# A change to a kernel

A Trainium2 kernel in raw Bass. Each change is traced through the code before it is run; then its result is given, and at the end why.

## The inputs

From the reference program:

~~~python
kernel_name = 'mk_adj_resnorm_d4_adj_r2_85d72c'
~~~

The reference program's inputs, by name, type and shape:

~~~text
x: float32 [8, 1024, 128]
adj: float32 [1024, 1024]
L0_gnn_g_w: float32 [257]
L0_gnn_g_b: float32 []
L0_gnn_weight: float32 [128, 128]
L0_gnn_bias: float32 [128]
L1_gnn_w: float32 [128, 128]
L1_gnn_a_src: float32 [128]
L1_gnn_a_dst: float32 [128]
L2_gnn_Theta1: float32 [640, 128]
L2_gnn_bias: float32 [128]
L3_gnn_weight_1: float32 [128, 128, 7]
~~~

## The kernel

This version passes the check below. Parts that the changes do not touch are left out, as marked.

~~~python
from contextlib import ExitStack
import concourse.bass as bass
from concourse import mybir
ALU = mybir.AluOpType
ACT = mybir.ActivationFunctionType
F32 = mybir.dt.float32
F32R = mybir.dt.float32r
BF16 = mybir.dt.bfloat16
U8 = mybir.dt.uint8
P = 128
S = 2
Q4 = 4
# ... lines 13 to 30 left out
):
    B, N, D = x.shape
    NB = N // P
    PAIRS = B // S
# ... lines 35 to 37 left out
    K_CONV = w_conv.shape[2]
# ... lines 39 to 53 left out
    with ctx:
        def sb(name, shape, dt=F32):
            return ctx.enter_context(nc.sbuf_tensor(name, shape, dt))
        def sem(name):
            return ctx.enter_context(nc.semaphore(name))
        def twice(name, cols):
            with ExitStack() as c:
                plain = c.enter_context(nc.sbuf_tensor(f"{name}_plain", [P, cols], F32))
            return plain, sb(name, [P, cols], F32R)
# ... lines 63 to 73 left out
        ident = sb("ident", [P, P])
# ... lines 75 to 77 left out
        w0 = sb("w0", [P, D + 2])
        w1 = sb("w1", [P, D + 2])
# ... lines 80 to 96 stand in the diff
        att_w_t = shift_t[:, 0, :]
        unwanted_plain, unwanted_r = twice("unwanted", N // 2)
        unwanted = unwanted_plain[:].bitcast(BF16)
        e_sd = sb("e_sd", [P, B, NB, 2])
        e_d2 = sb("e_d2", [P, B, NB])
        e_d8 = sb("e_d8", [P, B, NB])
# ... lines 103 to 122 left out
        RING = 5
        ring = ctx.enter_context(nc.psum_tensor("ring", [P, RING, 512], F32))
# ... lines 125 to 130 stand in the diff
            return (r3, r4)[n // 4][:, (n % 4) * N:(n % 4 + 1) * N]
        theta_all = r3[:, 0:K_CHEB * D].rearrange("p (k o) -> p k o", o=D)
        conv_all = r3[:, N:N + K_CONV * D]
# ... lines 134 to 139 left out
        def x_t0(p):
            return (r5[:], r4[:, 0:2 * N], r5[:], r3[:, 2 * N:4 * N])[p].rearrange("p (s n) -> p s n", s=S)
# ... lines 142 to 178 left out
        place, kinds = {}, []
        def unit(kind, *name):
            place[name] = len(kinds)
            kinds.append(kind)
# ... lines 183 to 189 left out
        def unit_at(ib):
            for half in range(2):
                unit("d", "at", ib, half)
        def unit_turn(p, s):
            for half in range(2):
                unit("a", "turn", p, s, half)
        def unit_head(p, s):
            for g in range(3):
                unit("a", "head", p, s, g)
# ... lines 199 to 224 stand in the diff
                unit("d", "row", p, ib)
                if ib == 5:
                    if p == PAIRS - 1:
                        unit("a", "shift", 1)
# ... lines 229 to 265 left out
        for p in range(PAIRS):
# ... lines 267 to 276 left out
            for ib in range(4, NB):
                unit("d", "z", p, ib)
        for q in range(QUADS):
            for ib in range(NB):
                if last_row(q, ib):
                    unit("d", "f", q, ib, 0)
                    unit("d", "f", q, ib, 1)
# ... lines 284 to 289 stand in the diff
        w0_in = sem("w0_in")
        adj_in = [sem(f"adj_in{n}") for n in range(NB)]
        w_r_in = sem("w_r_in")
        mix_in = sem("mix_in")
        att_in = sem("att_in")
        theta_in = sem("theta_in")
        conv_in = sem("conv_in")
        bias_in = sem("bias_in")
        zeroed = sem("zeroed")
        made = sem("made")
# ... lines 300 to 307 left out
        unit_ready = sem("unit_ready")
        freed = {"a": sem("freed_by_scalar"), "d": sem("freed_by_vector")}
# ... lines 310 to 318 stand in the diff
        h_saved = [sem(f"h_saved{b}") for b in range(B)]
        h_in = [sem(f"h_in{s}") for s in range(S)]
        dst_out = [sem(f"dst_out{b}") for b in range(B)]
        dst_in = [sem(f"dst_in{s}") for s in range(S)]
        shift_ready = sem("shift_ready")
        shift_out = [sem(f"shift_out{b}") for b in range(B)]
        shift_in = [sem(f"shift_in{s}") for s in range(S)]
        tile_free = sem("tile_free")
# ... lines 327 to 363 left out
        def _(sp):
# ... lines 365 to 384 left out
            def spread_shift(b):
                sp.wait_ge(shift_out[b], 16)
                sp.dma_start(shift_both(b % S), shift_row[b].partition_broadcast(P)).then_inc(shift_in[b % S], 16)
            def next_batch(b):
                sp.wait_ge(leaky_done, NB * (b - S + 1))
                spread_shift(b)
                sp.wait_ge(tile_free, NB * (b - S + 1))
                sp.wait_ge(h_saved[b], 16)
                sp.dma_start(h_ext[:, b % S, :, 0:D], h_kept[b]).then_inc(h_in[b % S], 16)
            for s in range(S):
                for half in range(2):
                    sl = slice(half * NB // 2, (half + 1) * NB // 2)
                    sp.dma_start(pair_of(0)[:, sl, s, :], x_v[s][:, sl, :]).then_inc(x0_in[s][half], 16)
# ... lines 398 to 410 stand in the diff
            spread_dst(1)
            keep_h(2)
# ... lines 413 to 436 left out
            shift_to_row(4)
            next_batch(3)
# ... lines 439 to 444 stand in the diff
                if n == 2:
                    sp.wait_ge(plain_in[0], 16)
                    sp.wait_ge(plain_lo_in[0], 16)
                sp.wait_ge(plain_saved[n % 2], 32 * (n // 2 + 1))
                sp.dma_start(at_lo[:, :, n * P:(n + 1) * P].bitcast(F32), plain_cols[1, n]).then_inc(plain_lo_in[n], 16)
# ... lines 450 to 455 stand in the diff
                sp.dma_start(at_lo[:, :, ib * P:(ib + 1) * P].bitcast(F32), at_cols[1, ib]).then_inc(at_in[ib], 16)
            for k in range(2):
                sp.wait_ge(sq_saved[k], 32 * NB)
            for ib in range(NB):
                sp.wait_ge(unit_ready, place["ut", PAIRS - 1, ib // 4, S - 1] + 1)
                sp.dma_start(at_hi[:, :, ib * P:(ib + 1) * P].bitcast(F32), sq_cols[0, ib]).then_inc(at_in[ib], 16)
                sp.dma_start(at_lo[:, :, ib * P:(ib + 1) * P].bitcast(F32), sq_cols[1, ib]).then_inc(at_in[ib], 16)
            def store(q, b0, b1, part=(0, Q4), n=0):
                sp.wait_ge(normed, q * NB + b1 + n)
                for s in range(*part):
                    sp.dma_start(out_v[Q4 * q + s][:, b0:b1, :], xq[q][:, b0:b1, s, :]).then_inc(stored, 16)
# ... lines 467 to 473 left out
        def _(pe):
            begun = [0]
            def bank(*name):
                u = place[name]
                if u >= RING:
                    pe.wait_ge(freed[kinds[u - RING]], order[u - RING])
                return u % RING
            def ready(ins, *name):
                assert begun[0] == place[name], (name, begun[0])
                begun[0] += 1
                ins.then_inc(unit_ready, 1)
# ... lines 485 to 498 left out
            def transposes_adj(ib):
                pe.wait_ge(adj_in[ib], 16)
                for half in range(2):
                    b = bank("at", ib, half)
                    for k in range(4):
                        jb = half * 4 + k
                        last = nc.tensor.transpose(ring[:, b, k * P:(k + 1) * P],
                                                   staged(ib)[:, jb * P:(jb + 1) * P], ident[:])
                    ready(last, "at", ib, half)
            def values(p, batches=range(S)):
                for s in batches:
                    pe.wait_ge(freed["a"], order[place["x", p, s, 1]])
                    for g, (b0, n) in enumerate(GROUPS):
                        b = bank("v", p, s, g)
                        for k in range(n):
# ... lines 514 to 540 stand in the diff
                    pe.wait_ge(freed["d"], order[place["at", ib, 1]])
                b = bank("row", p, ib)
                for jb in range(NB):
                    if ib == 0 and jb % 3 == 0:
                        pe.wait_ge(freed["d"], order[place["v", p, S - 1, jb // 3]])
                    for n, (a, v) in enumerate(((at_hi, v_hi), (at_hi, v_lo), (at_lo, v_hi))):
# ... lines 547 to 560 stand in the diff
                    b = bank("turn", p, s, half)
                    for k in range(4):
                        last = nc.tensor.transpose(ring[:, b, k * P:(k + 1) * P],
                                                   pair_of(p)[:, half * 4 + k, s, :], ident[:])
                    ready(last, "turn", p, s, half)
            def heads(p, s):
                pe.wait_ge(freed["a"], order[place["turn", p, s, 1]])
# ... lines 568 to 573 left out
            def turn_dst(b):
                pe.wait_ge(freed["a"], order[place["head", b // S, b % S, 2]])
# ... lines 576 to 662 left out
            def conv_products_x(p, ib):
# ... lines 664 to 666 left out
                for s in range(S):
                    for n, (lo, w) in enumerate(((0, 0), (1, 0), (0, 1))):
                        nc.tensor.matmul(ring[:, b, s * 2 * D:(s + 1) * 2 * D], x_tt(ib // 2, lo)[:, ib % 2, s, :],
                                         w3_parts[w][:, 0:2 * D], start=(s == 0 and n == 0), stop=False,
                                         skip_group_check=True)
            def conv_products_u(p, ib):
# ... lines 673 to 675 left out
                for s in range(S):
                    for n, (lo, w) in enumerate(((0, 0), (1, 0), (0, 1))):
                        last = nc.tensor.matmul(ring[:, b, s * 2 * D:(s + 1) * 2 * D],
                                                u_tt(s, lo)[:, (ib % 4) * P:(ib % 4 + 1) * P],
                                                w3_parts[w][:, 2 * D:4 * D], start=False, stop=(n == 2),
                                                skip_group_check=True)
# ... lines 682 to 702 left out
            pe.wait_ge(made, 1)
            for s in range(S):
# ... lines 705 to 707 left out
                warm(3)
# ... lines 709 to 764 stand in the diff
                    transposes_x(p + 1, 1)
# ... lines 766 to 785 left out
            for p in range(PAIRS):
                more = p + 1 < PAIRS
# ... lines 788 to 832 left out
        def _(act):
# ... lines 834 to 839 stand in the diff
                    nc.scalar.activation(x_t0(p)[:, s, half * HALF:(half + 1) * HALF], ring[:, u % RING, :], ACT.Copy,
                                         accum_out=x_sum[:, s, half:half + 1]).then_inc(freed["a"], 1)
            def value_high(p, batches=range(S)):
                for s in batches:
                    for g, (b0, n) in enumerate(GROUPS):
                        u = place["v", p, s, g]
                        act.wait_ge(unit_ready, u + 1)
                        nc.scalar.activation(v_hi[:, b0:b0 + n, s, :], v_view(u % RING, n)[:, :, 0:D], ACT.Copy,
                                             scale=w_r[:, 0:1]).then_inc(v_hi_done, 1)
            def copy_small(to, n, *name):
# ... lines 850 to 858 stand in the diff
                    act.wait_ge(unit_ready, u + 1)
                    nc.scalar.activation(at_hi[:, 4 * half:4 * half + 4, ib * P:(ib + 1) * P],
                                         ring[:, u % RING, :].rearrange("p (k c) -> p k c", k=4),
                                         ACT.Copy).then_inc(hi_done, 1)
            def norm0(p, half):
                act.wait_ge(nm0_ready, 2 * p + half + 1)
                for ib in range(4 * half, 4 * half + 4):
                    for s in range(S):
                        blk = pair_of(p)[:, ib, s, :]
                        last = nc.scalar.activation(blk, blk, ACT.Identity, bias=nm0[:, ib, s:s + 1],
                                                    scale=rs0[:, ib, s:s + 1])
# ... lines 870 to 878 left out
            def copy_heads(p, s):
# ... lines 880 to 882 left out
                for g, (b0, n) in enumerate(GROUPS):
                    u = place["head", p, s, g]
                    act.wait_ge(unit_ready, u + 1)
                    src = v_view(u % RING, n)
                    to = h_ext[:, s, b0:b0 + n, 0:D] if p == 0 else h_stage[:, b0:b0 + n, :]
# ... lines 888 to 906 left out
            def norm1(b):
                p, s = b // S, b % S
                act.wait_ge(nm1_ready, b + 1)
                for ib in range(NB):
                    blk = pair_of(p)[:, ib, s, :]
                    last = nc.scalar.activation(blk, blk, ACT.Identity, bias=nm1[:, s, ib:ib + 1],
                                                scale=rs1[:, s, ib:ib + 1])
# ... lines 914 to 934 left out
            def norm2(p, half):
                act.wait_ge(nm2_ready, 2 * p + half + 1)
                for ib in range(4 * half, 4 * half + 4):
                    for s in range(S):
                        blk = pair_of(p)[:, ib, s, :]
                        last = nc.scalar.activation(blk, blk, ACT.Identity, bias=nm2[:, ib, s:s + 1],
                                                    scale=rs2[:, ib, s:s + 1])
# ... lines 942 to 952 left out
            def t3_high(p, t):
                u = place["t3", p, t]
                act.wait_ge(unit_ready, u + 1)
                nc.scalar.activation(x_tt(t, 0).rearrange("p k s d -> p (k s d)"), ring[:, u % RING, :],
                                     ACT.Copy).then_inc(t3_hi_done, 1)
            def w3_high():
                act.wait_ge(w3_ready, 1)
                nc.scalar.activation(w3_parts[0], w3[:].rearrange("p k d -> p (k d)"), ACT.Copy).then_inc(w3_hi_done, 1)
            def conv_high(p, ib):
                u = place["z", p, ib]
                act.wait_ge(unit_ready, u + 1)
                nc.scalar.activation(zq(p // 2, 0)[:, ib, 2 * (p % 2):2 * (p % 2) + 2, :],
                                     ring[:, u % RING, :].rearrange("p (s c) -> p s c", s=S)[:, :, 0:D],
                                     ACT.Copy).then_inc(zq_hi_done, 1)
            col = g_w.rearrange("(n a) -> n a", a=1)
            act.dma_start(w0[:, D:D + 1], col[D:2 * D, :]).then_inc(w0_in, 16)
# ... lines 969 to 974 stand in the diff
                    act.wait_ge(w_r_in, 16)
                value_high(0, (s,))
# ... lines 977 to 983 stand in the diff
                    act.wait_ge(freed["a"], order[u])
                    act.sem_inc(wt_done, 1)
                if ib == 4:
                    copy_small(w1[:, D:D + 2], 2, "wsd")
                    act.wait_ge(freed["a"], order[place["wsd",]])
# ... lines 989 to 991 left out
            for p in range(1, PAIRS):
                value_high(p)
                if p == 1:
                    norm0(0, 0)
# ... lines 996 to 1002 stand in the diff
                copy_turn(p - 1, 0)
# ... lines 1004 to 1043 left out
            for p in range(PAIRS):
                more = p + 1 < PAIRS
# ... lines 1046 to 1052 stand in the diff
                    expo(base + 2)
                for ib in range(NB):
                    high(p, 0, ib)
                if more:
                    for t in HOP_TILES[0]:
                        expo(base + t)
                for ib in range(NB):
                    high(p, 1, ib)
                    if p == 0 and ib == 1:
# ... lines 1062 to 1067 stand in the diff
                if more:
                    norm1(S * p + S)
# ... lines 1070 to 1092 left out
            act.dma_start(out_v[B - 1][:, NB - 1:NB, :], xq[QUADS - 1][:, NB - 1:NB, Q4 - 1, :]).then_inc(stored, 16)
        @block.vector
        def _(dve):
            count = [0]
            def link(ins):
                count[0] += 1
                ins.then_inc(step, 1)
                dve.wait_ge(step, count[0])
            def value_low(p):
                for s in range(S):
                    for g, (b0, n) in enumerate(GROUPS):
                        u = place["v", p, s, g]
                        src = v_view(u % RING, n)
                        dve.wait_ge(v_hi_done, p * 2 * 3 + s * 3 + g + 1)
# ... lines 1107 to 1113 stand in the diff
            def at_low(ib):
                for half in range(2):
                    dve.wait_ge(hi_done, 2 * ib + half + 1)
                    sl = (slice(None), slice(4 * half, 4 * half + 4), slice(ib * P, (ib + 1) * P))
                    nc.vector.tensor_tensor(at_lo[sl], ring[:, place["at", ib, half] % RING, :].rearrange("p (k c) -> p k c", k=4),
                                            at_hi[sl].bitcast(F32), ALU.subtract).then_inc(freed["d"], 1)
# ... lines 1120 to 1147 stand in the diff
                if p > 0 and ib % 4 == 0:
                    dve.wait_ge(nm0_ready, 2 * (p - 1) + ib // 4 + 1)
# ... lines 1150 to 1155 stand in the diff
                    nc.vector.tensor_scalar(e_d2[:, b, :], e_sd[:, b, :, 1], SLOPE, None, ALU.mult)
                    nc.vector.tensor_scalar(e_d8[:, b, :], e_sd[:, b, :, 1], 1.0 - SLOPE, None, ALU.mult)
                for ib in range(b0, b1):
                    count[0] += 1
                    nc.vector.tensor_tensor_reduce(unwanted, mask_n[:, ib, :], dst_bc(b % S), 1.0, 3 * FAR,
                                                   ALU.add, ALU.max, top[:, ib:ib + 1]).then_inc(step, 1)
                    dve.wait_ge(step, count[0])
                if b1 < NB:
                    return
                src = e_sd[:, b, :, 0]
                link(nc.vector.tensor_tensor(z_t[:], src, top[:], ALU.add))
                link(nc.vector.scalar_tensor_tensor(out=m_t[:], in0=z_t[:], scalar=SLOPE, in1=z_t[:],
                                                    op0=ALU.mult, op1=ALU.max))
                nc.vector.tensor_tensor(shift[:, b, 0, :], src, m_t[:], ALU.subtract)
                nc.vector.scalar_tensor_tensor(out=shift[:, b, 1, :], in0=src, scalar=SLOPE, in1=m_t[:],
                                               op0=ALU.mult, op1=ALU.subtract).then_inc(shift_ready, 1)
# ... lines 1172 to 1182 left out
            def attended(b):
                p, s = b // S, b % S
                dve.wait_ge(tile_free, NB * (b + 1))
                for k0, (b0, n) in enumerate(GROUPS):
                    src = att[:, k0, 0:n * (D + 1)].rearrange("p (k c) -> p k c", c=D + 1)
# ... lines 1188 to 1207 left out
            def block_low(jb):
                dve.wait_ge(block_hi_done, jb + 1)
                nc.vector.tensor_tensor(block_lo(jb), block_in(jb), block_hi(jb).bitcast(F32),
                                        ALU.subtract).then_inc(block_lo_done, 1)
            def square_low(u):
                dve.wait_ge(sq_hi_done, u + 1)
                nc.vector.tensor_tensor(square_out(u, 1), ring[:, place["sq", u] % RING, :],
                                        square_out(u, 0).bitcast(F32), ALU.subtract).then_inc(freed["d"], 1)
            def low(p, k, ib):
# ... lines 1217 to 1220 left out
                nc.vector.tensor_tensor(z(k, 1)[:, ib, :], ring[:, u % RING, 0:S * D], z(k, 0)[:, ib, :].bitcast(F32),
                                        ALU.subtract).then_inc(freed["d"], 1)
            def chebyshev(p, ib):
                u = place["h", p, 1, ib]
# ... lines 1225 to 1231 stand in the diff
                for s in range(S):
                    last = nc.vector.bn_stats(stats[:, ib % 2, s, :], pair_of(p)[:, ib, s, :])
                link(last)
# ... lines 1235 to 1239 left out
            def x_low(p):
                dve.wait_ge(x_hi_done, p + 1)
                nc.vector.tensor_tensor(x_split(1), pair_of(p), x_split(0).bitcast(F32), ALU.subtract).then_inc(x_lo_done, 1)
            def u_low(p, half, s):
                dve.wait_ge(u_hi_done, 2 * S * p + S * half + s + 1)
                nc.vector.tensor_tensor(u_tt(s, 1), ring[:, place["ut", p, half, s] % RING, :], u_tt(s, 0).bitcast(F32),
                                        ALU.subtract).then_inc(freed["d"], 1)
# ... lines 1247 to 1251 left out
            def w3_low():
                for b in range(B - S, B):
                    dve.wait_ge(dst_out[b], 16)
                    dve.wait_ge(shift_out[b], 16)
                dve.wait_ge(w3_hi_done, 1)
                nc.vector.tensor_tensor(w3_parts[1], w3[:].rearrange("p k d -> p (k d)"), w3_parts[0].bitcast(F32),
                                        ALU.subtract).then_inc(w3_lo_done, 1)
            def conv_low(p, ib):
                u = place["z", p, ib]
                sl = (slice(None), ib, slice(2 * (p % 2), 2 * (p % 2) + 2), slice(None))
                src = ring[:, u % RING, :].rearrange("p (s c) -> p s c", s=S)
# ... lines 1263 to 1287 left out
            def cheb_weights():
# ... lines 1289 to 1293 left out
                nc.vector.tensor_scalar(w2[:, 0, :], w2[:, 0, :], 2.0, None, ALU.mult).then_inc(w2_ready, 1)
            def conv_weights():
                dve.wait_ge(conv_in, 16)
                cv = conv_all.rearrange("p (o k) -> p k o", k=K_CONV)
                nc.vector.tensor_copy(w3[:, 1, :], cv[:, 0, :])
                for k, to in ((1, 3), (2, 0), (3, 2)):
                    last = nc.vector.tensor_tensor(w3[:, to, :], cv[:, k, :], cv[:, k + 3, :], ALU.add)
# ... lines 1301 to 1333 stand in the diff
                else:
                    maximum(S + 1, 0, 2)
                    block_low(0)
                relation(p, 6)
# ... lines 1338 to 1370 left out
            dve.wait_ge(bias_in, 16)
            for p in range(PAIRS):
                more = p + 1 < PAIRS
# ... lines 1374 to 1376 left out
                if more:
                    for t in HOP_TILES[0]:
# ... lines 1379 to 1385 stand in the diff
                    if more:
                        for t in HOP_TILES.get(ib + 1, ()):
                            scores(base + t)
# ... lines 1389 to 1394 stand in the diff
                        attended_stats(S * p + S + 1)
                    chebyshev(p, ib)
# ... lines 1397 to 1428 left out
        def _(pool):
            count = [0]
            tt = pool.tensor_tensor
            def link(ins):
                count[0] += 1
                ins.then_inc(pool_step, 1)
                pool.wait_ge(pool_step, count[0])
# ... lines 1436 to 1492 left out
            def save_square(u):
                jb, half = u // 2, u % 2
                pool.wait_ge(freed["d"], order[place["sq", u]])
                for k in range(2):
                    pool.dma_start(sq_kept[k, jb, :, half * HALF:(half + 1) * HALF],
                                   square_out(u, k).bitcast(F32)).then_inc(sq_saved[u % 2], 16)
            def weigh(p):
# ... lines 1500 to 1508 stand in the diff
            pool.affine_select(out=ident[:], in_=ident[:], compare_op=ALU.not_equal, fill=1.0,
# ... lines 1510 to 1521 stand in the diff
            for p in range(PAIRS):
# ... lines 1523 to 1531 left out
                if p == PAIRS - 2:
                    pool.wait_ge(unit_ready, place["row", p, NB - 1] + 1)
                    load_block(0)
            pool.wait_ge(unit_ready, place["row", PAIRS - 1, NB - 1] + 1)
# ... lines 1536 to 1585 left out
~~~

## The check

Each version is built for the chip and then run in the instruction-level simulator with its race detector on. The run must end, and the outputs must be finite and agree with the reference within bounds. A version can fail by a data race, a semaphore race, a deadlock, NaN or inf, wrong values, a read of memory that it has not written, or a refusal by the build. The simulator fills memory that was never written with NaN and refuses most reads of bytes that still belong to an earlier tile.

## Change 1, to the kernel above

~~~diff
--- before.py
+++ after.py
@@ -80,17 +80,17 @@
         a_sd = sb("a_sd", [P, 2])
         w_r = sb("w_r", [P, 1])
         gb = sb("gb", [P, 1])
-        g_i = sb("g_i", [P, 1])
         bias0 = sb("bias0", [P, D])
-        bias2 = sb("bias2", [P, D])
         w2 = sb("w2", [P, 3, D])
-        w3 = sb("w3", [P, 4, D])
-        s_j = sb("s_j", [P, NB, S, 1])
+        w3_plain, w3_r = twice("w3", 4 * D)
+        w3 = w3_plain[:].rearrange("p (k d) -> p k d", k=4)
+        s_ij = sb("s_ij", [P, NB, S, 2])
         x_sum = sb("x_sum", [P, S, 2])
-        u_sb = sb("u_sb", [P, S])
-        mix = sb("mix", [P, S, D])
-        row = sb("row", [P, S, D])
-        y_t = row
+        row_plain, row_r = twice("row", S * D)
+        y_t = row_plain[:].rearrange("p (s d) -> p s d", s=S)
+        lhs = sb("lhs", [P, S, 3, 32])
+        fac_plain, fac_r = twice("fac_n", NB * 32)
+        flags = sb("flags", [P, 2])
         turned, turned_r = twice("turned", 4 * P)
         dst_t = turned[:, 0:S * P].rearrange("p (s c) -> p s c", s=S)
         shift_t = turned[:, S * P:2 * S * P].rearrange("p (s c) -> p s c", s=S)
@@ -125,6 +125,14 @@
         att = ctx.enter_context(nc.psum_tensor("att", [P, 3, 512], F32))
         GROUPS = [(0, 3), (3, 3), (6, 2)]
         TILES = 4
+        RANKS, PLACES = 9, 3 * 32
+        fac_n = fac_plain[:].rearrange("p (n c) -> p n c", n=NB)
+        fac_nr = fac_r[:].rearrange("p (n c) -> p n c", n=NB)
+        fac_t = w3_r[0:PLACES, 0:3 * P].rearrange("p (g c) -> p g c", g=3)
+        rhs = row_plain[0:PLACES, :]
+        rhs_r = row_r[0:PLACES, :]
+        bias2 = lhs[:].rearrange("p s g c -> p (s g c)")[:, 0:D]
+        lhs_rows = lhs[:, :, :, 0:RANKS].rearrange("p s g (a b) -> p s g a b", b=3)
         def pair_of(p):
             return xq[p // 2][:, :, 2 * (p % 2):2 * (p % 2) + 2, :]
         def staged(n):
@@ -199,26 +207,21 @@
         for s in range(S):
             unit_x(0, s)
             unit_v(0, (s,))
-        unit("d", "mix", 0)
         for ib in range(4):
             unit_at(ib)
-        for ib in range(0, NB, 2):
+        for ib in range(NB):
             unit("d", "row", 0, ib)
-            unit("d", "row", 0, ib + 1)
-            if ib == 0:
+            if ib == 2:
                 unit("a", "wt")
-                unit_at(4)
-            if ib == 2:
+            if ib == 3:
                 unit("a", "wsd")
-                unit_at(5)
-                unit_at(6)
-            if ib == 4:
-                unit_at(7)
+            if 2 <= ib < 6:
+                unit_at(ib + 2)
+            if ib == 5:
                 unit_x(1, 0)
         unit_x(1, 1)
         for p in range(1, PAIRS):
             unit_v(p)
-            unit("d", "mix", p)
             if p > 1:
                 unit("a", "dst", S * p - S - 1)
             for ib in range(NB):
@@ -284,6 +287,7 @@
                 else:
                     unit("d", "f", q, ib)
         order = [kinds[:u + 1].count(kinds[u]) for u in range(len(kinds))]
+        PARTS = (1, 1, 2, 2)
         HOP_TILES = {0: (3, 4), 1: (5, 6), 2: (7,), 4: (8, 9), 5: (10, 11), 6: (12, 13), 7: (14, 15)}
         x0_in = [[sem(f"x0_in{s}{half}") for half in range(2)] for s in range(S)]
         x_in = [sem(f"x_in{p}") for p in range(PAIRS)]
@@ -310,9 +314,17 @@
         v_hi_done = sem("v_hi_done")
         z_ready = sem("z_ready")
         u_ready = sem("u_ready")
-        u_copied = sem("u_copied")
+        prepared = sem("prepared")
+        flagged = sem("flagged")
+        bias_made = sem("bias_made")
+        fac_made = sem("fac_made")
+        fac_turned = sem("fac_turned")
+        fac_done = sem("fac_done")
+        lhs_begun = sem("lhs_begun")
+        lhs_made = sem("lhs_made")
         sum_ready = sem("sum_ready")
-        sum_done = sem("sum_done")
+        rhs_hi_done = sem("rhs_hi_done")
+        rhs_done = sem("rhs_done")
         mv0_ready = sem("mv0_ready")
         nm0_ready = sem("nm0_ready")
         norm0_done = sem("norm0_done")
@@ -398,13 +410,11 @@
             sp.wait_ge(x0_in[1][0], 16)
             for n in range(NB):
                 sp.dma_start(staged(n), adj_v[n]).then_inc(adj_in[n], 16)
-            sp.dma_start(bias2[:], b_cheb.partition_broadcast(P)).then_inc(bias_in, 16)
             for p in range(1, PAIRS):
                 load_x(p)
             sp.wait_ge(mask_made, NB)
             sp.wait_ge(unit_ready, place["row", 0, NB - 1] + 1)
             sp.dma_start(theta_all, theta.rearrange("(k f) o -> f k o", f=D)).then_inc(theta_in, 16)
-            sp.dma_start(conv_all, w_conv.rearrange("i o k -> i (o k)")).then_inc(conv_in, 16)
             dst_to_row(0)
             spread_dst(0)
             dst_to_row(1)
@@ -439,6 +449,8 @@
             spread_dst(7)
             shift_to_row(5)
             shift_to_row(6)
+            sp.wait_ge(sum_ready, PAIRS)
+            sp.dma_start(bias2, b_cheb.partition_broadcast(P)).then_inc(bias_in, 16)
             sp.wait_ge(at_saved, 32 * NB)
             for n in range(NB):
                 sp.wait_ge(unit_ready, place["sq", 2 * NB - 2 + n // 4] + 1)
@@ -450,6 +462,8 @@
             shift_to_row(7)
             for b in range(2 * S, B):
                 next_batch(b)
+            sp.wait_ge(tile_free, NB * B)
+            sp.dma_start(conv_all, w_conv.rearrange("i o k -> i (o k)")).then_inc(conv_in, 16)
             for ib in range(NB):
                 sp.wait_ge(unit_ready, place["h", PAIRS - 1, 1, ib] + 1)
                 sp.dma_start(at_hi[:, :, ib * P:(ib + 1) * P].bitcast(F32), at_cols[0, ib]).then_inc(at_in[ib], 16)
@@ -514,27 +528,33 @@
                             last = nc.tensor.matmul(v_view(b, n)[:, k, :], x_t0(p)[:, s, (b0 + k) * P:(b0 + k + 1) * P],
                                                     w0[:], start=True, stop=True)
                         ready(last, "v", p, s, g)
-            def input_sums(p):
-                b = bank("mix", p)
-                pe.wait_ge(freed["a"], order[place["x", p, S - 1, 1]])
-                for s in range(S):
-                    for half in range(2):
-                        last = nc.tensor.matmul(ring[:, b, s * D:(s + 1) * D],
-                                                x_sum[:, s, half:half + 1].to_broadcast([P, P]), w0[:, 0:D],
-                                                start=(half == 0), stop=(half == 1))
-                ready(last, "mix", p)
+            def turn_factors(p):
+                pe.wait_ge(fac_made, p + 1)
+                if p > 0:
+                    pe.wait_ge(fac_done, p)
+                for g in range(3):
+                    n = min(3, NB - 3 * g) * 32
+                    last = nc.tensor.transpose(att[0:n, 2, g * P:(g + 1) * P],
+                                               fac_plain[:, 3 * g * 32:3 * g * 32 + n], ident[:])
+                last.then_inc(fac_turned, 1)
             def weighted_inputs(p):
                 pe.wait_ge(z_ready, p + 1)
                 for s in range(S):
-                    for n in range(4):
+                    for n in range(PARTS[p]):
                         last = nc.tensor.matmul(att[:, 0, s:s + 1], weighted(p)[:, s, n, :], h_ext[:, 0, 0, D:D + 1],
-                                                start=(n == 0), stop=(n == 3))
+                                                start=(n == 0), stop=(n == PARTS[p] - 1))
                 last.then_inc(u_ready, 1)
-            def weighted_sums(p):
-                pe.wait_ge(u_copied, p + 1)
+            def other_factor(p):
+                pe.wait_ge(bias_made, 1)
+                if p > 0:
+                    pe.wait_ge(rhs_done, p)
+                to = att[0:PLACES, 1, 0:S * D].rearrange("p (s d) -> p s d", s=S)
+                nc.tensor.matmul(to, ident[:, 0:PLACES], bias0[:].unsqueeze(1).broadcast_to([P, S, D]),
+                                 start=True, stop=False, skip_group_check=True)
+                pe.wait_ge(lhs_made, p + 1)
                 for s in range(S):
-                    last = nc.tensor.matmul(att[:, 1, s * D:(s + 1) * D],
-                                            u_sb[:, s:s + 1].to_broadcast([P, P]), w0[:, 0:D], start=True, stop=True)
+                    last = nc.tensor.matmul(to[:, s, :], lhs[:, s, :, :].rearrange("p g c -> p (g c)"), w0[:, 0:D],
+                                            start=False, stop=True, skip_group_check=True)
                 last.then_inc(sum_ready, 1)
             def relation_hop(p, ib):
                 if p == 0:
@@ -547,14 +567,14 @@
                         nc.tensor.matmul(ring[:, b, 0:S * D], a[:, jb, ib * P:(ib + 1) * P],
                                          v[:, jb, :, :].rearrange("p s d -> p (s d)"),
                                          start=(jb == 0 and n == 0), stop=False)
-            def relation_mix(p, ib):
+            def rank_one(p, ib):
                 b = place["row", p, ib] % RING
                 if ib == 0:
-                    pe.wait_ge(freed["d"], order[place["mix", p]])
-                for s in range(S):
-                    last = nc.tensor.matmul(ring[:, b, s * D:(s + 1) * D], x_t0(p)[:, s, ib * P:(ib + 1) * P],
-                                            mix[:, s, :], start=False, stop=(s == S - 1))
-                ready(last, "row", p, ib)
+                    pe.wait_ge(fac_done, p + 1)
+                    pe.wait_ge(rhs_done, p + 1)
+                rows = slice(32 * (ib % 3), 32 * (ib % 3) + RANKS)
+                ready(nc.tensor.matmul(ring[:, b, 0:S * D], fac_t[rows, ib // 3, :], rhs_r[rows, :],
+                                       start=False, stop=True), "row", p, ib)
             def turn(p, s):
                 for half in range(2):
                     pe.wait_ge(norm0_done, 2 * p + half + 1)
@@ -709,56 +729,57 @@
                 if s == 0:
                     pe.wait_ge(w0_in, 48)
                 values(0, (s,))
-            input_sums(0)
             for ib in range(4):
                 transposes_adj(ib)
-            for ib in range(0, NB, 2):
+            relation_hop(0, 0)
+            turn_factors(0)
+            relation_hop(0, 1)
+            weighted_inputs(0)
+            other_factor(0)
+            relation_hop(0, 2)
+            for ib in range(3):
+                rank_one(0, ib)
+            pe.wait_ge(att_in, 48)
+            ready(nc.tensor.transpose(ring[:, bank("wt"), 0:P], w1[:, 0:D], ident[:]), "wt")
+            transposes_adj(4)
+            for ib in range(3, NB):
                 relation_hop(0, ib)
-                relation_hop(0, ib + 1)
-                if ib == 0:
-                    weighted_inputs(0)
-                relation_mix(0, ib)
-                relation_mix(0, ib + 1)
-                if ib == 0:
-                    pe.wait_ge(att_in, 48)
-                    ready(nc.tensor.transpose(ring[:, bank("wt"), 0:P], w1[:, 0:D], ident[:]), "wt")
-                    weighted_sums(0)
-                    transposes_adj(4)
-                if ib == 2:
+                rank_one(0, ib)
+                if ib == 3:
                     pe.wait_ge(wt_done, 1)
                     ready(nc.tensor.matmul(ring[:, bank("wsd"), 0:2], att_w_t, a_sd[:], start=True, stop=True), "wsd")
-                    transposes_adj(5)
-                    transposes_adj(6)
-                if ib == 4:
-                    transposes_adj(7)
+                if ib < 6:
+                    transposes_adj(ib + 2)
+                if ib == 5:
                     transposes_x(1, 0)
             transposes_x(1, 1)
             for p in range(1, PAIRS):
                 values(p)
-                input_sums(p)
                 if p > 1:
                     turn_dst(S * p - S - 1)
-                for ib in range(0, 6, 2):
+                for ib in range(4):
                     relation_hop(p, ib)
-                    relation_hop(p, ib + 1)
-                    if ib == 2:
-                        weighted_inputs(p)
-                    relation_mix(p, ib)
-                    relation_mix(p, ib + 1)
-                    if ib == 2:
-                        weighted_sums(p)
+                    if ib == 1:
+                        turn_factors(p)
+                weighted_inputs(p)
+                other_factor(p)
+                relation_hop(p, 4)
+                for ib in range(5):
+                    rank_one(p, ib)
+                relation_hop(p, 5)
+                rank_one(p, 5)
                 if p == PAIRS - 1:
                     turn_shift(1)
                 turn(p - 1, 0)
                 relation_hop(p, 6)
-                relation_mix(p, 6)
+                rank_one(p, 6)
                 if p == 1:
                     pe.wait_ge(wsd_done, 1)
                 heads(p - 1, 0)
                 if p + 1 < PAIRS:
                     transposes_x(p + 1, 0)
                 relation_hop(p, 7)
-                relation_mix(p, 7)
+                rank_one(p, 7)
                 turn_dst(S * p - S)
                 turn(p - 1, 1)
                 if p + 1 < PAIRS:
@@ -834,6 +855,8 @@
             def copy_x(p, s):
                 if p == 1 and s == 0:
                     act.wait_ge(mask_made, NB // 2 + 2)
+                if p > 0 and s == 0:
+                    act.wait_ge(lhs_begun, p)
                 for half in range(2):
                     u = place["x", p, s, half]
                     act.wait_ge(unit_ready, u + 1)
@@ -850,9 +873,13 @@
                 u = place[name]
                 act.wait_ge(unit_ready, u + 1)
                 nc.scalar.activation(to, ring[:, u % RING, 0:n], ACT.Copy).then_inc(freed["a"], 1)
-            def copy_weighted(p):
-                act.wait_ge(u_ready, p + 1)
-                nc.scalar.activation(u_sb[:], att[:, 0, 0:S], ACT.Copy).then_inc(u_copied, 1)
+            def copy_factors(p):
+                act.wait_ge(fac_turned, p + 1)
+                nc.scalar.activation(fac_t[:, 0:2, :], att[0:PLACES, 2, 0:2 * P].rearrange("p (g c) -> p g c", g=2), ACT.Copy)
+                nc.scalar.activation(fac_t[0:64, 2, :], att[0:64, 2, 2 * P:3 * P], ACT.Copy).then_inc(fac_done, 1)
+            def rhs_high(p):
+                act.wait_ge(sum_ready, p + 1)
+                nc.scalar.activation(rhs_r, att[0:PLACES, 1, 0:S * D], ACT.Copy).then_inc(rhs_hi_done, 1)
             def at_high(ib):
                 for half in range(2):
                     u = place["at", ib, half]
@@ -969,6 +996,14 @@
             act.dma_start(w0[:, D + 1:D + 2], col[0:D, :]).then_inc(w0_in, 16)
             act.dma_start(w0[:, 0:D], w_rel).then_inc(w0_in, 16)
             act.dma_start(w_r[:], g_w[2 * D:2 * D + 1].partition_broadcast(P)).then_inc(w_r_in, 16)
+            places = ident[:, 0:PLACES].rearrange("p (g c) -> p g c", g=3)[:, :, 0:RANKS]
+            some = unwanted_plain[:, 0:RANKS].rearrange("p (g c) -> p g c", g=3)
+            act.wait_ge(made, 1)
+            nc.scalar.activation(some, places.rearrange("p g (a b) -> p g a b", b=3)[:, :, :, 2], ACT.Copy,
+                                 accum_out=flags[:, 0:1]).then_inc(flagged, 1)
+            act.wait_ge(flagged, 1)
+            nc.scalar.activation(some, places[:, :, 6:9], ACT.Copy, scale=-1.0,
+                                 accum_out=flags[:, 1:2]).then_inc(flagged, 1)
             for s in range(S):
                 copy_x(0, s)
                 if s == 0:
@@ -977,7 +1012,11 @@
             for ib in range(NB):
                 at_high(ib)
                 if ib == 3:
-                    copy_weighted(0)
+                    act.wait_ge(mix_in, 32)
+                    act.wait_ge(flagged, 2)
+                    nc.scalar.activation(bias0[:], bias0[:], ACT.Copy, scale=flags[:, 0:1]).then_inc(bias_made, 1)
+                    copy_factors(0)
+                    rhs_high(0)
                     u = place["wt",]
                     act.wait_ge(unit_ready, u + 1)
                     nc.scalar.activation(att_w_t, ring[:, u % RING, 0:P], ACT.Copy).then_inc(freed["a"], 1)
@@ -996,7 +1035,8 @@
                 if p > 1:
                     copy_dst(S * p - S - 1)
                 norm0(p - 1, 1)
-                copy_weighted(p)
+                copy_factors(p)
+                rhs_high(p)
                 if p == PAIRS - 1:
                     block_high(0)
                     copy_shift(1)
@@ -1046,7 +1086,6 @@
                 base = S * NB * (p + 1)
                 if not more:
                     x_high(0)
-                    w3_high()
                 for t in range(NB // 2):
                     copy_t("t", p, t)
                 if p == 0:
@@ -1062,6 +1101,8 @@
                         copy_shift(B - 1)
                     if p > 0 and ib == 2:
                         norm2(p - 1, 1)
+                    if not more and ib == 5:
+                        w3_high()
                     if more:
                         for t in HOP_TILES.get(ib + 1, ()):
                             expo(base + t)
@@ -1107,7 +1148,7 @@
                         nc.vector.scalar_tensor_tensor(
                             out=v_lo[:, b0:b0 + n, s, :], in0=src[:, :, 0:D], scalar=w_r[:, 0:1],
                             in1=v_hi[:, b0:b0 + n, s, :].bitcast(F32), op0=ALU.mult, op1=ALU.subtract)
-                        nc.vector.tensor_copy(s_j[:, b0:b0 + n, s, :], src[:, :, D + 1:D + 2]).then_inc(freed["d"], 1)
+                        nc.vector.tensor_copy(s_ij[:, b0:b0 + n, s, :], src[:, :, D:D + 2]).then_inc(freed["d"], 1)
             def mask_plain(n):
                 dve.wait_ge(adj_in[n], 16)
                 nc.vector.tensor_scalar(mask_n[:, n, :], staged(n), 0.0, FAR, ALU.is_le, ALU.mult).then_inc(mask_made, 1)
@@ -1120,28 +1161,44 @@
             def mask_turned(jb):
                 nc.vector.tensor_scalar(mask_t[:, jb, :], at_hi[:, jb, :].bitcast(F32), 0.0, None,
                                         ALU.is_le).then_inc(mask_t_made, 1)
-            def mixes(p):
-                u = place["mix", p]
-                dve.wait_ge(unit_ready, u + 1)
-                src = ring[:, u % RING, 0:S * D].rearrange("p (s d) -> p s d", s=S)
-                for t in range(S):
-                    nc.vector.scalar_tensor_tensor(out=mix[:, t, :], in0=src[:, t, :], scalar=g_i[:, 0:1],
-                                                   in1=ident[:], op0=ALU.mult, op1=ALU.add)
-                nc.vector.scalar_tensor_tensor(out=row[:], in0=src, scalar=gb[:, 0:1],
-                                               in1=bias0[:].unsqueeze(1).broadcast_to([P, S, D]),
-                                               op0=ALU.mult, op1=ALU.add).then_inc(freed["d"], 1)
-            def sums(p):
-                dve.wait_ge(freed["d"], order[place["mix", p]])
-                dve.wait_ge(sum_ready, p + 1)
-                nc.vector.tensor_tensor(row[:], att[:, 1, 0:S * D].rearrange("p (s d) -> p s d", s=S), row[:],
-                                        ALU.add).then_inc(sum_done, 1)
-                dve.wait_ge(sum_done, p + 1)
-            def relation(p, ib):
+            def factors(p):
+                s_i = s_ij[:, :, :, 0]
+                dve.wait_ge(freed["d"], order[place["v", p, S - 1, 2]])
+                if p == 0:
+                    dve.wait_ge(prepared, 1)
+                else:
+                    dve.wait_ge(fac_turned, p)
+                link(nc.vector.tensor_copy(fac_nr[:, :, 0:2], s_i))
+                nc.vector.tensor_tensor(fac_nr[:, :, 3:5], s_i, fac_n[:, :, 0:2], ALU.subtract)
+                nc.vector.tensor_copy(fac_nr[:, :, 6:8], fac_n[:, :, 0:2]).then_inc(fac_made, 1)
+                dve.wait_ge(freed["a"], order[place["x", p, S - 1, 1]])
+                if p > 0:
+                    dve.wait_ge(sum_ready, p)
+                for s in range(S):
+                    half = [x_sum[:, s, k:k + 1].unsqueeze(1).broadcast_to([P, 3, 3]) for k in range(2)]
+                    last = nc.vector.tensor_tensor(lhs_rows[:, s, :, :, s], half[0], half[1], ALU.add)
+                last.then_inc(lhs_begun, 1)
+            def row_factors(p):
+                dve.wait_ge(mix_in, 32)
+                dve.wait_ge(lhs_begun, p + 1)
+                dve.wait_ge(u_ready, p + 1)
+                for s in range(S):
+                    last = nc.vector.scalar_tensor_tensor(
+                        out=lhs_rows[:, s, :, :, 2], in0=lhs_rows[:, s, :, :, s], scalar=gb[:, 0:1],
+                        in1=att[:, 0, s:s + 1].unsqueeze(1).broadcast_to([P, 3, 3]), op0=ALU.mult, op1=ALU.add)
+                last.then_inc(lhs_made, 1)
+            def other_factor(p):
+                dve.wait_ge(flagged, 2)
+                dve.wait_ge(rhs_hi_done, p + 1)
+                nc.vector.scalar_tensor_tensor(out=rhs_r, in0=rhs, scalar=flags[0:PLACES, 1:2],
+                                               in1=att[0:PLACES, 1, 0:S * D], op0=ALU.mult, op1=ALU.add).then_inc(rhs_done, 1)
+            def relation_add(p, ib):
                 u = place["row", p, ib]
                 dve.wait_ge(unit_ready, u + 1)
                 nc.vector.tensor_tensor(pair_of(p)[:, ib, :, :], ring[:, u % RING, 0:S * D].rearrange("p (s d) -> p s d", s=S),
-                                        row[:], ALU.add).then_inc(freed["d"], 1)
-                dve.wait_ge(freed["d"], order[u])
+                                        pair_of(p)[:, ib, :, :], ALU.add).then_inc(freed["d"], 1)
+            def relation_stats(p, ib):
+                dve.wait_ge(freed["d"], order[place["row", p, ib]])
                 for s in range(S):
                     last = nc.vector.bn_stats(stats[:, ib % 2, s, :], pair_of(p)[:, ib, s, :])
                 link(last)
@@ -1150,6 +1207,9 @@
                 for s in range(S):
                     last = nc.vector.bn_aggr(mv0[:, ib, s, :], stats[:, ib % 2, s, :])
                 last.then_inc(mv0_ready, 1)
+            def relation(p, ib):
+                relation_add(p, ib)
+                relation_stats(p, ib)
             def maximum(b, b0, b1):
                 if b0 == 0:
                     dve.wait_ge(dst_in[b % S], 16 * (b // S + 1))
@@ -1225,7 +1285,7 @@
                 blk = pair_of(p)[:, ib, :, :].rearrange("p s d -> p (s d)")
                 dve.wait_ge(unit_ready, u + 1)
                 nc.vector.tensor_tensor(y_t[:], ring[:, u % RING, 0:S * D].rearrange("p (s d) -> p s d", s=S),
-                                        bias2[:].unsqueeze(1).broadcast_to([P, S, D]), ALU.add).then_inc(freed["d"], 1)
+                                        bias2.unsqueeze(1).broadcast_to([P, S, D]), ALU.add).then_inc(freed["d"], 1)
                 dve.wait_ge(freed["d"], order[u])
                 link(nc.vector.scalar_tensor_tensor(out=blk, in0=y_t[:].rearrange("p s d -> p (s d)"), scalar=0.0,
                                                     in1=blk, op0=ALU.max, op1=ALU.add))
@@ -1301,33 +1361,50 @@
                 last.then_inc(w3_ready, 1)
             dve.wait_ge(w_r_in, 16)
             value_low(0)
-            dve.wait_ge(made, 1)
-            dve.wait_ge(mix_in, 48)
-            mixes(0)
+            factors(0)
             for ib in range(4):
                 at_low(ib)
-            mask_plain(0)
-            sums(0)
-            for ib in range(NB):
-                relation(0, ib)
-                for n in {1: (4,), 3: (5, 6), 5: (7,)}.get(ib, ()):
-                    at_low(n)
-                if ib < NB - 1:
-                    mask_plain(ib + 1)
+            for n in range(3):
+                mask_plain(n)
+            row_factors(0)
+            other_factor(0)
+            for ib in range(3):
+                relation_add(0, ib)
+            at_low(4)
+            for ib in range(3):
+                relation_stats(0, ib)
+            for ib in range(3, NB):
+                mask_plain(ib)
+                relation_add(0, ib)
+                if ib < 6:
+                    at_low(ib + 2)
+                relation_stats(0, ib)
             for p in range(1, PAIRS):
                 value_low(p)
-                mixes(p)
+                factors(p)
                 if p == 1:
-                    for jb in range(NB):
+                    for jb in range(NB - 1):
                         mask_turned(jb)
+                    row_factors(p)
+                    other_factor(p)
+                    mask_turned(NB - 1)
+                elif p == PAIRS - 2:
+                    maximum(0, 0, 7)
+                    row_factors(p)
+                    other_factor(p)
                 else:
-                    maximum(S * (p - 2), 0, 7 if p == PAIRS - 2 else NB)
-                sums(p)
-                for ib in range(6):
-                    relation(p, ib)
+                    maximum(S, 0, 5)
+                    row_factors(p)
+                    maximum(S, 5, 6)
+                    other_factor(p)
+                    maximum(S, 6, NB)
+                for ib in range(5):
+                    relation_add(p, ib)
+                for ib in range(5):
+                    relation_stats(p, ib)
+                relation(p, 5)
                 if p == 1:
                     cheb_weights()
-                    conv_weights()
                 elif p == PAIRS - 2:
                     maximum(0, 7, NB)
                     maximum(1, 0, 1)
@@ -1379,7 +1456,6 @@
                         scores(base + t)
                 else:
                     x_low(0)
-                    w3_low()
                 for ib in range(NB):
                     if more and ib == 3:
                         attended(S * p + S)
@@ -1389,6 +1465,10 @@
                     low(p, 1, ib)
                     if more and ib == 4:
                         attended_stats(S * p + S)
+                    if not more and ib == 3:
+                        conv_weights()
+                    if not more and ib == 6:
+                        w3_low()
                 for ib in range(NB):
                     if more and ib == 0:
                         attended(S * p + S + 1)
@@ -1500,9 +1580,13 @@
                 pool.wait_ge(freed["d"], order[place["v", p, S - 1, 2]])
                 part = weighted(p)
                 for s in range(S):
-                    last = tt(part[:, s, :, :], pair_of(p)[:, :, s, :], s_j[:, :, s, :].to_broadcast([P, NB, D]), ALU.mult)
-                link(last)
-                tt(part[:, :, 0:4, :], part[:, :, 0:4, :], part[:, :, 4:NB, :], ALU.add).then_inc(z_ready, 1)
+                    last = tt(part[:, s, :, :], pair_of(p)[:, :, s, :], s_ij[:, :, s, 1:2].to_broadcast([P, NB, D]), ALU.mult)
+                n = NB
+                while n > PARTS[p]:
+                    link(last)
+                    n //= 2
+                    last = tt(part[:, :, 0:n, :], part[:, :, 0:n, :], part[:, :, n:2 * n, :], ALU.add)
+                last.then_inc(z_ready, 1)
             pool.memset(h_ext[:, :, :, D:D + 1], 1.0)
             pool.memset(ident[:], 0.0).then_inc(zeroed, 1)
             pool.wait_ge(zeroed, 1)
@@ -1510,12 +1594,14 @@
                                base=0, pattern=[[-1, P]], channel_multiplier=1).then_inc(made, 1)
             pool.memset(eps_t[:], EPS)
             pool.memset(half_t[:], -0.5)
+            pool.memset(lhs[:], 0.0)
+            pool.memset(fac_plain[:], 0.0)
             link(pool.memset(minus_t[:], -1.0))
-            col = g_w.rearrange("(n a) -> n a", a=1)
+            pool.memset(fac_n[:, :, 2:3], 1.0)
+            pool.memset(fac_n[:, :, 8:9], 1.0).then_inc(prepared, 1)
             pool.wait_ge(x0_in[1][0], 16)
             pool.dma_start(gb[:], g_b.rearrange("(a b) -> a b", a=1)[0].partition_broadcast(P)).then_inc(mix_in, 16)
             pool.dma_start(bias0[:], b_rel.partition_broadcast(P)).then_inc(mix_in, 16)
-            pool.dma_start(g_i[:], col[D:2 * D, :]).then_inc(mix_in, 16)
             pool.dma_start(w1[:, 0:D], w_att).then_inc(att_in, 16)
             pool.dma_start(a_sd[:, 0:1], a_src.rearrange("(n a) -> n a", a=1)).then_inc(att_in, 16)
             pool.dma_start(a_sd[:, 1:2], a_dst.rearrange("(n a) -> n a", a=1)).then_inc(att_in, 16)
~~~

### Trace

1. Hunks in order.
- Tiles: `g_i`, `bias2`, `s_j`, `u_sb`, `mix` go; `w3` and `row` become `twice` pairs; `s_ij`, `lhs`, `fac_n`, `flags` appear.
- Views: `fac_t` lies in `w3_r`, `rhs` in `row`, `bias2` in `lhs`.
- Units: "mix" goes; "row" and "at" interleave differently.
- Semaphores: `prepared`, `flagged`, `bias_made`, `fac_*`, `lhs_*`, `rhs_*`.
- SP: the bias2 and conv loads move late.
- PE: `turn_factors` (att bank 2), `weighted_inputs` (bank 0), `other_factor` (bank 1), `rank_one` (ring).
- ACT: flags, bias scaling, `copy_factors`, `rhs_high`, later `w3_high`.
- DVE: `factors`, `row_factors`, `other_factor`, split `relation`, later `conv_weights` and `w3_low`.
- Pool: a `PARTS` reduction, three memset groups, two mix DMAs.

2. Algebra. `places` picks column 32g+3a+b. `flags[:,0]` is 1 where b=2, and `flags[:,1]` is -1 where a=2. `fac_n` columns are hi,hi,1 / lo,lo,0 / hi,hi,1. The right factor holds hi for a=0 and a=1, and `rhs*(-1)+att` = lo for a=2. The product is hi·hi + lo·hi + hi·lo, with 1·hi + 1·lo for b=2. Row b=s carries W^T·xsum of batch s. The other batch's row is zero, because `lhs` is memset and only column s is written. Row b=2 carries gb·xsum + u plus the flagged bias. The old `ident` term of `mix` supplied x; `relation_add` now adds `pair_of(p)`. The sum agrees.

3. Shapes. For ib=0, rows 0:9 and group 0; ib=5, rows 64:73, group 1; ib=7, rows 32:41, group 2. `copy_factors` fills group 2 on partitions 0:64, which covers ib=6 and 7. K=9 starts at 0, 32 or 64, which are row-group starts in the Trainium skill's TensorE page. Could a row tile collide in one bank? Consecutive `rank_one` calls hit different ring banks, except rows 5 and 6 of p=0, where `bank` waits until row 5 is freed. A hop into the same bank has K=128 and occupies every row group, so it is not a disjoint row tile running beside it.

4. First writers. `fac_plain` and `lhs` are memset, then `link(pool.memset(minus_t...))` waits, then columns 2 and 8 are set and `prepared` rises. `factors(0)` waits `prepared, 1`, so zeros precede DVE's columns. `flags`: ACT waits `made`, the second activation waits `flagged, 1`, and consumers wait 2. `some` shares `unwanted`, first used by `maximum` at p=2, after DVE's own `flagged, 2` wait.

5. Mix DMAs: two remain, so 32 is the full count. ACT scales `bias0` after `mix_in, 32`; PE waits `bias_made`. DVE reads `gb` after 32. The removed `made` wait on DVE guarded `ident`, which no printed new DVE operation reads.

6. PSUM `att`. Bank 2: `turn_factors(p)` waits `fac_done, p`, raised by the second copy. Bank 0: DVE's read precedes `lhs_made`, which PE waited for in `other_factor(p-1)`. Bank 1: PE waits `rhs_done, p`, and that DVE instruction itself waited for ACT's `rhs_hi_done`. The `start=True` matmul covers all 96×256 outputs, so both later `start=False` matmuls add onto set bits.

7. SBUF reuse across pairs. `fac_n` is rewritten after `fac_turned, p`; `lhs` after `sum_ready, p`; `x_sum` by `copy_x` after `lhs_begun, p`. Could `fac_t` for p=1 overwrite operands of `rank_one(0,7)`? ACT waits for the transposes of p=1, later on PE, and matmuls complete in program order. `s_ij` and `pair_of` are read by Pool's `weigh(p)`. DVE passes `u_ready`, hence `z_ready`, before either is rewritten.

8. Unit order for p=0 from row0: rows 0,1,2 at offsets 0-2, wt 3, at4 4-5, row3 6, wsd 7, at5 8-9, row4 10, at6 11-12, row5 13, at7 14-15. PE issues in this sequence. DVE frees rows 0-2, at4, row3, at5, row4, at6, row5, at7, so the `freed["d"]` counts match `order`.

9. Deadlock at p=0? at4's second half, offset 5, needs row0 freed. `relation_add(0,0)` needs `rhs_done`, hence ACT's `rhs_high`, issued after `at_high(3)`, before `at_high(4)`. PE reaches `other_factor(0)` after hop 1, where `bias_made` comes from that same ACT place and `lhs_made` from DVE after `at_low(3)` and masks 0-2. wsd, offset 7, needs row2. Every edge points backward.

10. p≥1: rows 0-4 fill five banks before `rank_one`; hop 5 needs row0, and DVE adds 0-4 before any stats. Row 4 may need dst freed, and ACT's `copy_dst` precedes `copy_factors`. At p=3 `maximum(S,0,5)`, `(5,6)`, `(6,NB)` covers eight once; at p=2 0-7 stays split 7+1.

11. Pool: p=0 halves 8→4→2→1, p=2 8→4→2, each fold linked, the last raising `z_ready`. PE sums `PARTS[p]` slices.

12. Late loads. Does `bias_in` now block DVE before SP can reach it? The load stands after `shift_to_row(6)`. It waits `sum_ready, 4`, long met. The place where batch 6's maximum runs is left out. The plain reloads already stood behind `shift_to_row(6)`, and batch 7's shift is copied in hop 0 of p=0, so no cycle follows from the printed lines.

13. `conv_all` waits `tile_free` 64, reached with p=2, before SP's waits on p=3 hops. What else occupies r3 there is not shown. `conv_weights` runs after low ib=3, `w3_high` after high ib=5, `w3_low` after low ib=6; each waits only on earlier work. `w3` overwrites `fac_t` long after `unit_ready` for the last row. `bias2` overwrites `lhs` after `sum_ready, 4`, and DVE waits `bias_in`.

14. Space. Removed: 4+512+64+8+1024 bytes. Added: 128+768+1024+8. The net is about +316 bytes per partition; the full total is not formable.

15. No fault stands. The riskiest new access is `fac_t` and `rhs` being rewritten per pair, closed by PE order through `fac_turned` and `sum_ready`. Remaining doubt sits in the hidden use of r3 and the SP order. A pass is forecast.

Verdict before the run: it passes the check (chance of passing: 82 in 100).

### Result

The version read memory that it had not written, or went out of bounds.

~~~text
RuntimeError: Attempt to read data for sbuf tensor fac_n_plain (id: 43) accessed memory that's potentially conflicting with
  - fac_n (line 56, 
~~~

## Trying a fix

The message, cut after `fac_n (line 56,`, refuses a read through `fac_n_plain`, id 43, whose bytes conflict with tensor `fac_n`. `twice` frees the plain tensor and places an F32R tensor over it. In `factors`, `tensor_copy` writes columns 0:2 through `fac_nr`; the next two instructions read them through `fac_n`, a view of `fac_plain`, and `turn_factors` reads `fac_plain` too. The change's line `fac_plain, fac_r = twice("fac_n", NB * 32)` sets this off. Every access to `fac_n` should name one tensor, with F32R writes still rounding. Redirecting only the reads would leave the Pool memsets under the other name, so the plain view becomes a bitcast of `fac_r`. The same slip stands at `rhs`: ACT writes `rhs_r`, then DVE reads `row_plain`. There only the read needs the bitcast.

~~~diff
--- before.py
+++ after.py
@@ -90,5 +90,6 @@
         y_t = row_plain[:].rearrange("p (s d) -> p s d", s=S)
         lhs = sb("lhs", [P, S, 3, 32])
-        fac_plain, fac_r = twice("fac_n", NB * 32)
+        fac_r = sb("fac_n", [P, NB * 32], F32R)
+        fac_plain = fac_r[:].bitcast(F32)
         flags = sb("flags", [P, 2])
         turned, turned_r = twice("turned", 4 * P)
@@ -130,5 +131,5 @@
         fac_nr = fac_r[:].rearrange("p (n c) -> p n c", n=NB)
         fac_t = w3_r[0:PLACES, 0:3 * P].rearrange("p (g c) -> p g c", g=3)
-        rhs = row_plain[0:PLACES, :]
+        rhs = row_r[0:PLACES, :].bitcast(F32)
         rhs_r = row_r[0:PLACES, :]
         bias2 = lhs[:].rearrange("p s g c -> p (s g c)")[:, 0:D]
~~~

Memsets, rounded writes and F32 reads of the factors now share one tensor, and `rhs` reads the tensor that ACT wrote. Kept kernel lines such as `at_hi[sl].bitcast(F32)` use the same form. Space and semaphore counts stay as they were. `w3` and `y_t` use their plain tensors in a later phase and write before reading, so they should stand. The remaining risk is a later fault that this early stop hid, likely in the left-out load order or in r3. Chance of passing: 76 in 100.

The patched version passed the check.

The pass confirms that `fac_n` under one allocated name, and `rhs` read through `row_r`, satisfy the check; no run tested either hunk alone, and the patched version was not run on a chip. Order, operations and synchronisation stay as they were, so the patch only quiets the check and gives up nothing. "Every access to `fac_n` should name one tensor" was followed; `row` still passes with `y_t` on `row_plain` in its own later phase.

## Why change 1 failed

The check's statement gives the rule: most reads are refused where their bytes still belong to another tile. Before the change, `row` was one tensor, and printed read-backs of rounded tiles, such as `at_hi[sl].bitcast(F32)`, kept to one. If both names of a pair start at one address, as equal sizes and the freed slot suggest, a chip would read the intended bytes; the allocator is not printed.

The trace in hindsight. Step 4 is where the fault was missed: "so zeros precede DVE's columns" is true and closes the order of writes to `fac_n`, but not the name of the read. Step 1 named `w3` and `row` as `twice` pairs but listed `fac_n`, which is also one, only among the new tiles, and no later step opened `twice`. Step 2 used `rhs*(-1)+att` without noticing that `rhs` is `row_plain` while ACT writes `rhs_r`. Step 7 likewise treated `fac_n` as one buffer. Plain and F32R names were taken as interchangeable.

The printed `with ExitStack() as c:` shows that the plain tensor is released before its partner exists. The contrast between `at_hi[sl].bitcast(F32)` and `fac_n[:, :, 0:2]` was visible. Step 15's "No fault stands" falls with this. The recounts of step 8's offsets and step 14's +316 bytes hold.

To carry over. When a change puts a buffer under two allocated names on the same bytes, check for each read that those bytes were last written under that same name; a dtype view by `bitcast` of one tensor keeps one owner.
